# A change to a kernel

A Trainium2 kernel in raw Bass. Each change is traced through the code before it is run; then its result is given, and at the end why.

## The kernel

This version passes the check below. Parts that the changes do not touch are left out, as marked.

~~~python
import concourse.bass as bass
from concourse import mybir
from contextlib import ExitStack
def adaln_moe_program(nc, x, wqkvT, bias, woT, routerT, gate_up, down, cond, wmod,
                      rope, consts, token_ids, out):
    FP32, BF16, FP16 = mybir.dt.float32, mybir.dt.bfloat16, mybir.dt.float16
    I32, U32 = mybir.dt.int32, mybir.dt.uint32
    ACT, ALU, AX = mybir.ActivationFunctionType, mybir.AluOpType, mybir.AxisListType
    B, S, H = x.shape
    P = 128
    TPB = S // P
    HC = H // P
    NH = 16
    D = H // NH
    E, _, GU = gate_up.shape
    I = GU // 2
    K = 8
    CAP = 128
    TOK = B * S
    SLOTS = E * CAP
    ROW = H + 4
    NACC = 4
    ACCROWS = TOK + CAP
    EW = HC * (GU + 1) + H
    EARLY = 32
    GRP = 8
    SCALE = 1.0 / float(D) ** 0.5
    EPS = 1e-5
    FAR = -3.0e38
    BIGSLOT = 2 * SLOTS
    slot_rows = nc.dram_tensor("slot_rows", [SLOTS, ROW], FP32, kind="Internal").ap()
    sums = [nc.dram_tensor(f"sum{a}", [ACCROWS, H], FP32, kind="Internal").ap() for a in range(NACC)]
    mod_dram = nc.dram_tensor("mod_rows", [B, 6 * H], FP32, kind="Internal").ap()
    ctx = ExitStack()
    with ctx:
        def sb(name, shape, dt=FP32):
            return ctx.enter_context(nc.sbuf_tensor(name, shape, dt))
        def sem(name):
            return ctx.enter_context(nc.semaphore(name))
        arena = sb("arena", [P, E * EW])
# ... lines 41 to 49 left out
        NXE = 8
        stage = sb("stage", [P, NXE * (ROW + 5) + 2 * HC * CAP + 6 * I + 2 * CAP + NACC * H])
        def region(whole, at, limit):
            cur = [at]
            def take(shape, dt=FP32, parts=P):
                n = 1
                for d in shape:
                    n *= d
                w = n * (2 if dt in (BF16, FP16) else 4) // 4
                v = whole[0:parts, cur[0]:cur[0] + w]
                cur[0] += w
                assert cur[0] <= limit
                v = v if dt == FP32 else v.bitcast(dt)
                names = "abcde"[:len(shape)]
                if len(shape) == 1:
                    return v
                return v.rearrange("p (" + " ".join(names) + ") -> p " + " ".join(names), **dict(zip(names, shape)))
            return take
# ... lines 68 to 73 left out
        hidT = ffn([2, CAP], parts=I)
        gatew = ffn([NXE])
        meta = ffn([NXE, 4])
        ye = ffn([NACC, H])
        SC = TPB * S - P
        scratch = region(arena, EARLY * EW, E * EW)
        probT = scratch([2, 4 * SC])
        v_aug = scratch([TPB, NH, 32])
        qT = scratch([NH // 2, S], FP16)
        kT = scratch([NH // 2, S], FP16)
        h1T = scratch([HC, S])
        xn = scratch([TPB, H])
        rope1 = scratch([TPB, 2 * H])
        rope2 = scratch([2 * H])
        q_split = scratch([TPB, NH, 4, D], FP16)
        k_split = scratch([TPB, NH, 4, D], FP16)
        att_sb = scratch([2, 512])
        att_tok = scratch([TPB, H])
        attT = scratch([HC, S])
        wqkv_sb = scratch([HC, 3 * H])
        wo_sb = scratch([HC, H])
        modB = scratch([B, 3 * H])
        h2T = scratch([HC, S])
        mod_sb = scratch([6 * H], parts=B)
        before = region(arena, EARLY * EW, EARLY * EW + 2 * 4 * SC)
        wmod_sb = before([HC, 6 * H])
        at = EARLY * EW + 2 * 4 * SC + TPB * NH * 32
        before = region(arena, at, at + NH * S)
        bias_p = before([3, P], BF16, parts=4 * H // P)
        at += NH * S // 2 + HC * S + TPB * H + (TPB + 1) * 2 * H + TPB * NH * 4 * D
        before = region(arena, at, at + 8 * H)
        bias_f = before([2, P], parts=4 * H // P)
        at += 2 * 512
        before = region(arena, at, at + 4 * H)
        mod_t = before([2, 2, H], parts=B)
        early = region(stage, 0, stage.shape[1])
        rope_sb = sb("rope_sb", [P, TPB, 2, D])
        sent = early([TPB, ROW])
        sent_idx = early([TPB, K], U32)
        ident16 = early([P], FP16)
        identb = early([P], BF16)
        maskb = early([P], BF16)
        maskTb = early([P], BF16)
        prefixb = early([P], BF16)
        onesb = sb("onesb", [P, P], BF16)[:, :]
        pickb = early([NH, P], BF16)
        ones3 = early([P], BF16, parts=3)
        bias3 = early([4 * H], BF16, parts=3)
        condT = sb("condT", [P, 4, HC, B])
        modT = sb("modT", [P, 4, B])
        stats = sb("stats", [P, B * TPB, 6])
        mv1 = sb("mv1", [P, B * TPB, 2])
        rs1 = sb("rs1", [P, 4, B * TPB])
        mv2 = sb("mv2", [P, TPB, 2])
        rs2 = sb("rs2", [P, 4, TPB])
        rmax = sb("rmax", [P, TPB, NH])
        negr = early([TPB, NH])
        neg2 = early([TPB, 2, 4, NH], BF16)
        negT = early([S], BF16)
        rden = sb("rden", [P, TPB, NH])
        logit = early([TPB, E])
        logit_rep = early([TPB, E])
        top8 = sb("top8", [P, TPB, K])
        exp8 = sb("exp8", [P, TPB, K])
        sum8 = sb("sum8", [P, TPB])
        sel = early([TPB, E], BF16)
        seen = early([TPB + 1, E], BF16)
        code = early([2, TPB, E])
        code8 = sb("code8", [P, TPB, K])
        slot_idx = sb("slot_idx", [P, TPB, K], U32)
        bank = [ctx.enter_context(nc.psum_tensor(f"bank{i}", [P, 512], FP32)) for i in range(8)]
        bank16 = [b[:, :].bitcast(FP16) for b in bank]
        bankb = [b[:, :].bitcast(BF16) for b in bank]
        s_c = sem("consts_loaded")
# ... lines 148 to 156 left out
        s_ew = sem("early_experts_loaded")
# ... lines 158 to 187 left out
        a_kT = sem("kT_ready")
        p_s1 = sem("scores_for_max")
        v_max = sem("max_taken")
        v_neg = sem("neg_max_split")
# ... lines 192 to 195 left out
        p_pv = sem("pv_done")
# ... lines 197 to 202 left out
        v_x2 = sem("x2_variance")
# ... lines 204 to 206 left out
        a_h2T = sem("h2T_ready")
        p_log = sem("logits_in_bank")
        v_top = sem("top8_ready")
        a_sum = sem("sum8_ready")
        v_sel = sem("picks_ready")
        p_cum = sem("ranks_in_bank")
        v_ones = sem("ones_ready")
        v_rank = sem("ranks_bank_free")
        v_slot = sem("slots_ready")
        g_sent = sem("rows_moved")
        g_free = sem("rows_free")
        g_scat = sem("rows_scattered")
        g_rcol = sem("router_columns")
        xe_ld = [sem(f"slot_rows_loaded{j}") for j in range(NXE)]
        v_meta = sem("meta_copied")
        p_xeT = sem("xeT_in_bank")
        a_xeT = sem("xeT_ready")
        p_gu = sem("gate_up_in_bank")
        a_tg = sem("tanh_gate_ready")
        a_w = sem("gate_weight_ready")
        v_hid = sem("hidden_ready")
        p_hidT = sem("hiddenT_in_bank")
        a_hidT = sem("hiddenT_ready")
        p_ye = sem("expert_out_in_bank")
        v_ye = sem("expert_out_ready")
        added = [sem(f"added{a}") for a in range(NACC)]
        sum_ld = [[sem(f"sums_loaded{a}_{b}") for b in range(B)] for a in range(NACC)]
        v_out = sem("out_ready")
        s_out = sem("out_stored")
        groups = [[par + 8 * half + 2 * i for i in range(4)] for par in range(2) for half in range(2)]
        row0 = [64 * (g // 2) for g in range(4)]
        part = arena[:, 0:NACC * B * TPB * H].rearrange("p (a b t h) -> p a b t h", a=NACC, b=B, t=TPB)
        def sum_of(e):
            return e % NACC
        def adds_before(e, a):
            return sum(1 for n in range(e) if sum_of(n) == a)
        ALL = range(TPB)
        chunks = [(g, 0, 4, 0) for g in range(4)] + [(g, i0, 2, 1) for g in range(4) for i0 in (0, 2)]
        def back_bank(what, alt):
            return bank[{"attT": (6, 3), "o": (7, 1), "h2T": (0, 2), "router": (7, 1)}[what][alt]]
        def tiles(ts):
            return slice(ts[0], ts[-1] + 1)
        def rope_part(t, n):
            return (rope1[:, t, n * H:(n + 1) * H].rearrange("p (h o d) -> p h o d", h=NH, o=1)
                    .broadcast_to([P, NH, 2, D]))
        block = ctx.enter_context(nc.Block())
        def linker(eng, chain):
            n = [0]
            def link(ins):
                n[0] += 1
                ins.then_inc(chain, 1)
                eng.wait_ge(chain, n[0])
            def clear():
                eng.sem_clear(chain)
                n[0] = 0
            return link, clear
        @block.sync
        def _(sp):
# ... lines 265 to 281 left out
            sp.dma_start(router_sb[:, :, :], routerT.rearrange("(k p) n -> p k n", p=P)).then_inc(s_w2, 16)
            def load_experts(e0, n, s):
                some = bass.ds(e0, n)
                for k in range(HC):
                    sp.dma_start(expert_w[:, some, k * (GU + 1):k * (GU + 1) + GU],
                                 gate_up[some, k * P:(k + 1) * P, :].rearrange("e p f -> p e f")).then_inc(s, 16)
                sp.dma_start(expert_w[0:I, some, HC * (GU + 1):EW],
                             down[some, :, :].rearrange("e i h -> i e h")).then_inc(s, 16)
            sp.wait_ge(s_zero, 1)
            def fill_slots(n):
                sp.dma_start(slot_rows[n * 1024:(n + 1) * 1024, :].rearrange("(e c) r -> c e r", c=CAP),
                             zero_row[:, None, :].broadcast_to([P, 8, ROW])).then_inc(s_fill, 16)
            for n in range(2):
                fill_slots(n)
            sp.wait_ge(v_mod, 1)
            sp.dma_start(mod_dram[:, 2 * H:], mod_sb[:, 2 * H:]).then_inc(s_md, 16)
            sp.wait_ge(s_md, 16)
            sp.dma_start(modB, mod_dram[None, :, 2 * H:5 * H].broadcast_to([P, B, 3 * H])).then_inc(s_mb, 16)
            sp.dma_start(gbB[:, :, :], mod_dram[None, :, 5 * H:6 * H].broadcast_to([P, B, H])).then_inc(s_mb, 16)
            for n in range(2, 8):
                fill_slots(n)
            for a in range(NACC):
                sp.dma_start(sums[a].rearrange("(n p) h -> p n h", p=P),
                             zero_row[:, None, 0:H].broadcast_to([P, ACCROWS // P, H])).then_inc(s_fill, 16)
            for e0 in range(0, EARLY, GRP):
                load_experts(e0, GRP, s_ew)
            sp.wait_ge(v_slot, B * TPB)
            load_experts(EARLY, GRP, s_lw[0])
            sp.wait_ge(g_scat, 16 * K * B * TPB)
            def load_slots(i, j, first):
                e = GRP * i + j
                if not first:
                    sp.wait_ge(v_meta, e - GRP + 1)
                    sp.wait_ge(p_xeT, e - GRP + 1)
                sp.dma_start(xe[:, j, :], slot_rows.rearrange("(e c) r -> c e r", c=CAP)[:, e, :]).then_inc(xe_ld[j], 16)
            for j in range(GRP):
                load_slots(0, j, True)
            def load_eight(i, s, first_expert, every):
                for j in range(GRP):
                    load_slots(i, j, False)
                    if s is not None and j % every == 0:
                        load_experts(first_expert + 2 * j // every, 2, s)
            load_eight(1, s_lw[1], EARLY + GRP, 2)
            with sp.Fori(2, 6) as i:
                load_eight(i, s_lw[2], EARLY + GRP + 4 * i, 4)
# ... lines 327 to 339 left out
        def _(pool):
            link, clear = linker(pool, gch)
            nc.gpsimd.memset(ones3, 1.0)
            pool.wait_ge(s_bias, 16)
            link(nc.gpsimd.tensor_copy(bias_p[:, 0, :], bias_f[:, 0, :]))
            link(nc.gpsimd.tensor_tensor(bias_f[:, 1, :], bias_f[:, 0, :], bias_p[:, 0, :], ALU.subtract))
            link(nc.gpsimd.tensor_copy(bias_p[:, 1, :], bias_f[:, 1, :]))
            link(nc.gpsimd.tensor_tensor(bias_f[:, 0, :], bias_f[:, 1, :], bias_p[:, 1, :], ALU.subtract))
            nc.gpsimd.tensor_copy(bias_p[:, 2, :], bias_f[:, 0, :]).then_inc(g_bias, 1)
            link(nc.gpsimd.memset(zero_row[:, :], 0.0))
            pool.wait_ge(s_c, 48)
            nc.gpsimd.tensor_copy(zero_row[:, H + 2:H + 3].bitcast(I32), tok[:, B * TPB:B * TPB + 1]).then_inc(s_zero, 1)
            def fresh_rows(b):
                nc.gpsimd.memset(rows[:, :, H + 3:H + 4], 0.0)
                nc.gpsimd.tensor_copy(rows[:, :, H + 2:H + 3].bitcast(I32),
                                      tok[:, TPB * b:TPB * (b + 1)].rearrange("p (t o) -> p t o", o=1)).then_inc(g_free, 1)
            fresh_rows(0)
            nc.gpsimd.tensor_copy(ident16, ident)
            nc.gpsimd.memset(v_aug, 0.0).then_inc(g_zv, 1)
            pool.wait_ge(g_zv, 1)
            nc.gpsimd.memset(v_aug[:, :, :, D:D + 1], 1.0)
            nc.gpsimd.tensor_copy(identb, ident)
            nc.gpsimd.tensor_copy(maskb, cst[:, P:2 * P]).then_inc(g_csts, 1)
            nc.gpsimd.tensor_copy(maskTb, cst[:, 2 * P:3 * P])
            nc.gpsimd.tensor_copy(prefixb, cst[:, 3 * P:4 * P])
            nc.gpsimd.tensor_copy(pickb[:, :, :], cst[:, 4 * P:4 * P + NH, None].broadcast_to([P, NH, P])).then_inc(g_csts, 1)
            pool.wait_ge(s_w2, 32)
            def router_columns(e0, e1):
                for k in range(HC):
                    c = k * (GU + 1) + GU
                    nc.gpsimd.tensor_copy(expert_w[:, e0:e1, c:c + 1],
                                          router_sb[:, k, e0:e1].rearrange("p (e o) -> p e o", o=1)).then_inc(g_rcol, 1)
            router_columns(0, EARLY)
            pool.wait_ge(s_fill, 16 * (8 + NACC))
            def scatter(b):
                src, idx = rows, slot_idx
                pool.wait_ge(g_free, b + 1)
                if b < B - 1:
                    pool.wait_ge(v_slot, TPB * (b + 1))
                    nc.gpsimd.tensor_copy(sent_idx[:, :, :], slot_idx[:, :, :])
                    nc.gpsimd.tensor_copy(sent[:, :, :], rows[:, :, :]).then_inc(g_sent, 1)
                    pool.wait_ge(g_sent, b + 1)
                    fresh_rows(b + 1)
                    src, idx = sent, sent_idx
                for t in range(TPB):
                    pool.wait_ge(v_slot, TPB * b + t + 1)
                    for k in range(K):
                        pool.indirect_dma_start(
                            slot_rows, bass.IndirectOffsetOnAxis(ap=idx[:, t, k:k + 1], axis=0),
                            src[:, t, :], None, bounds_check=SLOTS - 1, oob_is_err=False).then_inc(g_scat, 16)
            for b in range(B):
                scatter(b)
                pool.wait_ge(g_scat, 16 * K * (b + 1) * TPB)
            router_columns(EARLY, E)
            def add_expert(e):
                a, j = sum_of(e), e % GRP
                pool.wait_ge(v_ye, e + 1)
                if adds_before(e, a):
                    pool.wait_ge(added[a], 16 * adds_before(e, a))
                pool.indirect_dma_start(
                    sums[a], bass.IndirectOffsetOnAxis(ap=meta[:, j, 2:3].bitcast(U32), axis=0),
                    ye[:, j % NACC, :], None, bounds_check=ACCROWS - 1, oob_is_err=True,
                    compute_op=ALU.add).then_inc(added[a], 16)
            for e in range(E):
                add_expert(e)
        @block.scalar
        def _(act):
# ... lines 407 to 410 left out
            def rstd_guess(rs):
                link(nc.scalar.activation(rs[:, 1, :], rs[:, 0, :], ACT.Ln))
                return nc.scalar.activation(rs[:, 2, :], rs[:, 1, :], ACT.Exp, scale=-0.5)
# ... lines 414 to 416 left out
            def front(it):
                act.wait_ge(p_xnT, it + 1)
                for k in range(HC):
                    nc.scalar.activation(h1T[:, k, :], bank[3][:, k * S:(k + 1) * S], ACT.Identity,
                                         bias=modT[:, k, bass.ts(it, 1)], scale=modT[:, 2 + k, bass.ts(it, 1)]).then_inc(a_h1T, 1)
            def high(it, t):
                act.wait_ge(v_rope, TPB * it + t + 1)
                nc.scalar.activation(q_split[:, t, :, 0:2, :], rope_part(t, 0), ACT.Copy).then_inc(a_hi, 1)
                nc.scalar.activation(k_split[:, t, :, 0::2, :], rope_part(t, 1), ACT.Copy).then_inc(a_hi, 1)
            def softmax(b, it):
                n = 0
                for g in range(4):
                    if g >= 2:
                        act.wait_ge(p_pv, 4 * b + g - 1)
                    for part in range(3):
                        act.wait_ge(p_s2, 12 * b + n + 1)
# ... lines 433 to 437 left out
                    if g >= 2:
                        half = g - 2
                        act.wait_ge(p_pv, 4 * b + 2 * half + 2)
                        nc.scalar.activation(att_sb[:, half, :], bank[7][:, :], ACT.Copy).then_inc(a_att, 1)
            def v_copy(it):
                act.wait_ge(p_qkv, TPB * (it + 1))
                nc.scalar.activation(v_aug[:, :, :, 0:D], bank[3][:, :].rearrange("p (t h d) -> p t h d", t=TPB, h=NH),
                                     ACT.Copy).then_inc(a_vaug, 1)
            def k_copy(it, t):
                act.wait_ge(p_qkT, 4 * it + 2 * t + 2)
                src = bank16[(0, 3)[t]].rearrange("p (g q) -> p g q", q=P)
                nc.scalar.activation(kT[:, :, t * P:(t + 1) * P], src, ACT.Copy).then_inc(a_kT, 1)
            def att_copy(ts, n, alt):
                act.wait_ge(p_attT, n)
                q = slice(ts[0] * P, (ts[-1] + 1) * P)
                nc.scalar.activation(attT[:, :, q], back_bank("attT", alt)[:, :].rearrange("p (k q) -> p k q", k=HC)[:, :, q],
                                     ACT.Copy).then_inc(a_attT, 1)
            def rstd(ts, n):
                act.wait_ge(v_x2, n)
                rstd_guess(rs2[:, :, tiles(ts)]).then_inc(a_rs2, 1)
            def h2_copy(ts, n, alt):
                act.wait_ge(p_h2T, n)
                q = slice(ts[0] * P, (ts[-1] + 1) * P)
                nc.scalar.activation(h2T[:, :, q], back_bank("h2T", alt)[:, :].rearrange("p (k q) -> p k q", k=HC)[:, :, q],
                                     ACT.Copy).then_inc(a_h2T, 1)
            def exp_sums(ts, n):
                act.wait_ge(v_top, n)
                for t in ts:
                    nc.scalar.activation(exp8[:, t, :], top8[:, t, :], ACT.Exp, bias=rows[:, t, H:H + 1],
                                         accum_out=sum8[:, t:t + 1]).then_inc(a_sum, 1)
            def negs(it):
                act.wait_ge(p_negT, it + 1)
                nc.scalar.activation(negT, bankb[0][:, 0:S], ACT.Copy).then_inc(a_negT, 1)
            front(0)
            act.wait_ge(v_var1, 2)
# ... lines 473 to 476 left out
            for n in range(1, 3):
                nc.scalar.activation(mod_sb[:, n * 512:(n + 1) * 512], bank[5 + n][0:B, :], ACT.Copy).then_inc(a_mod, 1)
            act.wait_ge(g_csts, 1)
            v_copy(0)
# ... lines 481 to 513 left out
            def expert_steps(i, j, first, last):
                s = GRP * i + j
                if not last:
                    act.wait_ge(p_xeT, s + 1)
                    if not (first and j < 2):
                        act.wait_ge(p_gu, s - 1)
                    nc.scalar.activation(xeT[:, j % 2, :], bank[j % 2][:, 0:HC * CAP], ACT.Copy).then_inc(a_xeT, 1)
                if not (first and j < 1) and not (last and j > 0):
                    q = (j - 1) % GRP
                    act.wait_ge(p_gu, s)
                    act.wait_ge(v_meta, s)
                    if not (first and j < 3):
                        act.wait_ge(v_hid, s - 2)
                    nc.scalar.activation(tanhg[:, q % 2, :], bank[2 + q % 2][:, 0:I], ACT.Tanh, scale=0.5).then_inc(a_tg, 1)
                    if not first:
                        act.wait_ge(v_ye, s - GRP + (j == 0))
                    nc.scalar.activation(gatew[:, q:q + 1], bank[2 + q % 2][:, GU:GU + 1], ACT.Exp,
                                         bias=meta[:, q, 0:1]).then_inc(a_w, 1)
                if not (first and j < 2) and not (last and j > 1):
                    q = (j - 2) % GRP
                    act.wait_ge(p_hidT, s - 1)
                    if not (first and j < 4):
                        act.wait_ge(p_ye, s - 3)
                    nc.scalar.activation(hidT[:, q % 2, :], bank[4 + q % 2][0:I, 0:CAP], ACT.Copy).then_inc(a_hidT, 1)
            for j in range(GRP):
                expert_steps(0, j, True, False)
# ... lines 540 to 545 left out
        def _(pe):
            mm = nc.tensor.matmul
            def keep_warm(n, idle=bank[0]):
                for _ in range(n):
                    mm(idle[:, :], onesb, onesb[:, None, :].broadcast_to([P, 4, P]), start=True, stop=True)
# ... lines 551 to 554 left out
            for n in range(4):
                for k in range(HC):
                    last = mm(bank[4][:, n * B:(n + 1) * B], wmod_sb[:, k, n * P:(n + 1) * P], condT[:, 3, k, :],
                              start=k == 0, stop=k == HC - 1)
            last.then_inc(p_modT, 1)
            keep_warm(6)
            pe.wait_ge(s_c, 48)
            def mod_rows():
                pe.wait_ge(s_m, 16)
                for n in range(1, 3):
                    for k in range(HC):
                        last = mm(bank[5 + n][0:B, :], condT[:, 3, k, :], wmod_sb[:, k, n * 512:(n + 1) * 512],
                                  start=k == 0, stop=k == HC - 1)
                last.then_inc(p_mod, 1)
            def front(it):
                if not isinstance(it, int) or it > 0:
                    pe.wait_ge(a_kT, TPB * it)
                pe.wait_ge(v_xn, it + 1)
                for t in range(TPB):
                    for k in range(HC):
                        last = nc.tensor.transpose(bank[3][:, k * S + t * P:k * S + (t + 1) * P],
                                                   xn[:, t, k * P:(k + 1) * P], ident)
                last.then_inc(p_xnT, 1)
            def qkv(it, t, what=(0, 1)):
                pe.wait_ge(a_h1T, HC * (it + 1))
                for n in what:
                    dst, c0, c1 = ((bank[1 + t][:, :], 0, 2 * H), (bank[3][:, t * H:(t + 1) * H], 2 * H, 3 * H))[n]
                    for k in range(HC):
                        mm(dst, h1T[:, k, t * P:(t + 1) * P], wqkv_sb[:, k, c0:c1], start=k == 0, stop=False)
                    last = mm(dst, ones3, bias3[:, c0:c1], start=False, stop=True)
                if 1 in what:
                    last.then_inc(p_qkv, 1)
            def split_transposes(it, t):
                pe.wait_ge(v_split, TPB * it + t + 1)
                if t == 1:
                    pe.wait_ge(a_vaug, it + 1)
                for src, bk in ((q_split, (1, 2)[t]), (k_split, (0, 3)[t])):
                    flat = src[:, t, :, :, :].rearrange("p h a c -> p (h a c)")
                    for g in range(NH // 2):
                        last = nc.tensor.transpose(bank16[bk][:, g * P:(g + 1) * P], flat[:, g * P:(g + 1) * P], ident16)
                    last.then_inc(p_qkT, 1)
            def scores_for_max(it, n0, n1, b):
                for n in range(n0, n1):
                    g, i0, nh, qt = chunks[n]
                    if n in (0, 4):
                        pe.wait_ge(v_qT, TPB * it + qt + 1)
                        pe.wait_ge(a_kT, TPB * it + qt + 1)
                    r = slice(row0[g], row0[g] + 64)
                    heads = groups[g][i0:i0 + nh]
                    bk = bank[4 + n % 3]
                    if n >= 3:
                        pe.wait_ge(v_max, 12 * it + n - 2)
                    elif b is None and n == 2:
                        pe.wait_ge(a_mod, 2)
                    w = (qt + 1) * P
                    view = bk[:, 0:len(heads) * w].rearrange("p (h k) -> p h k", k=w)
                    mm(view[:, :, w - P:w], identb, maskb[:, None, :].broadcast_to([P, len(heads), P]),
                       start=True, stop=False, skip_group_check=True)
                    for i, h in enumerate(heads):
                        last = mm(view[:, i, :], qT[r, h // 2, qt * P:(qt + 1) * P], kT[r, h // 2, 0:w],
                                  start=False, stop=i == len(heads) - 1, skip_group_check=True)
                    last.then_inc(p_s1, 1)
            def neg_transposes(it):
                pe.wait_ge(v_neg, it + 1)
                for t in range(TPB):
                    last = nc.tensor.transpose(bankb[0][:, t * P:(t + 1) * P],
                                               neg2[:, t, :, :, :].rearrange("p a c h -> p (a c h)"), identb)
                last.then_inc(p_negT, 1)
            def attend(b):
                pe.wait_ge(a_negT, b + 1)
                n = 0
                def pv(g):
                    if g == 0:
                        pe.wait_ge(v_rank, b + 1)
                    pe.wait_ge(a_exp, 12 * b + 3 * g + 3)
                    if g == 2:
                        pe.wait_ge(a_att, 2 * b + 1)
                    for kt in range(TPB):
                        for i, h in enumerate(groups[g]):
                            c = (g % 2) * S
                            src = (probT[:, g % 2, i * S:(i + 1) * S] if kt == 0 else
                                   probT[:, g % 2, 4 * S + i * P:4 * S + (i + 1) * P])
                            last = mm(bank[7][32 * i:32 * i + 32, c + kt * P:c + S], v_aug[:, kt, h, :], src,
                                      start=kt == 0, stop=kt == TPB - 1, skip_group_check=True)
                    last.then_inc(p_pv, 1)
                for g in range(4):
                    r = slice(row0[g], row0[g] + 64)
                    rn = slice(row0[g], row0[g] + 32)
                    for heads, kt in ((groups[g][0:2], 0), (groups[g][2:4], 0), (groups[g], 1)):
                        bk = bank[4 + n % 3]
                        if n >= 3:
                            pe.wait_ge(a_exp, 12 * b + n - 2)
                        w = (TPB - kt) * P
                        view = bk[:, 0:len(heads) * w].rearrange("p (h q) -> p h q", q=w)
                        mm(view[:, :, 0:P], identb, maskTb[:, None, :].broadcast_to([P, len(heads), P]),
                           start=True, stop=False, skip_group_check=True)
                        for i, h in enumerate(heads):
                            mm(view[:, i, :], kT[r, h // 2, kt * P:(kt + 1) * P], qT[r, h // 2, kt * P:S],
                               start=False, stop=False, skip_group_check=True)
                            last = mm(view[:, i, :], pickb[rn, h, :], negT[rn, kt * P:S],
                                      start=False, stop=i == len(heads) - 1, skip_group_check=True)
                        last.then_inc(p_s2, 1)
                        n += 1
                    if g > 0:
                        pv(g - 1)
                pv(3)
            def att_transposes(b):
                pe.wait_ge(a_att, 2 * b + 2)
                for t in range(TPB):
                    for g in range(4):
                        last = nc.tensor.transpose(bank[4 + t][:, g * P:(g + 1) * P],
                                                   att_sb[:, g // 2, (g % 2) * S + t * P:(g % 2) * S + (t + 1) * P], ident)
                    last.then_inc(p_attq, 1)
            def out_transposes(b, ts, alt):
                for t in ts:
                    pe.wait_ge(v_att, TPB * b + t + 1)
                    for k in range(HC):
                        last = nc.tensor.transpose(back_bank("attT", alt)[:, k * S + t * P:k * S + (t + 1) * P],
                                                   att_tok[:, t, k * P:(k + 1) * P], ident)
                last.then_inc(p_attT, 1)
            def o_proj(ts, n, alt):
                pe.wait_ge(a_attT, n)
                for t in ts:
                    dst = back_bank("o", alt)[:, t * H:(t + 1) * H]
                    for k in range(HC):
                        mm(dst, attT[:, k, t * P:(t + 1) * P], wo_sb[:, k, :], start=k == 0, stop=False)
                    last = mm(dst, ones3, bias3[:, 3 * H:4 * H], start=False, stop=True)
                last.then_inc(p_o, 1)
            def h2_transposes(ts, n, alt):
                pe.wait_ge(v_h2, n)
                for t in ts:
                    for k in range(HC):
                        last = nc.tensor.transpose(back_bank("h2T", alt)[:, k * S + t * P:k * S + (t + 1) * P],
                                                   rows[:, t, k * P:(k + 1) * P], ident)
                last.then_inc(p_h2T, 1)
            def router(ts, n, alt):
                pe.wait_ge(a_h2T, n)
                for t in ts:
                    for k in range(HC):
                        last = mm(back_bank("router", alt)[:, t * E:(t + 1) * E], h2T[:, k, t * P:(t + 1) * P],
                                  router_sb[:, k, :], start=k == 0, stop=k == HC - 1)
                last.then_inc(p_log, 1)
            def ranks(ts, n, alt):
                pe.wait_ge(v_sel, n)
                for t in ts:
                    dst = back_bank("router", alt)[:, 256 + t * E:256 + (t + 1) * E]
                    mm(dst, prefixb, sel[:, t, :], start=True, stop=False)
                    last = mm(dst, onesb, seen[:, t, :], start=False, stop=True)
                last.then_inc(p_cum, 1)
# ... lines 704 to 756 left out
            with pe.Fori(1, B - 1) as it:
                one_round(it, True)
            one_round(B - 1, False)
            attend(B - 1)
            att_transposes(B - 1)
            for t in ALL:
                out_transposes(B - 1, (t,), t)
                o_proj((t,), B + t, t)
            for t in ALL:
                keep_warm(4)
                h2_transposes((t,), B + t, t)
                router((t,), B + t, t)
                ranks((t,), B + t, t)
            pe.wait_ge(v_slot, TPB * B)
            pe.wait_ge(g_scat, 16 * K * B * TPB)
            keep_warm(7)
            pe.wait_ge(g_rcol, HC)
            pe.wait_ge(s_ew, 16 * 3 * EARLY // GRP)
            def expert_steps(i, j, first, last_):
                s = GRP * i + j
                if not last_:
                    pe.wait_ge(xe_ld[j], 16 * i + 16)
                    if not (first and j < 2):
                        pe.wait_ge(a_xeT, s - 1)
                    for k in range(HC):
                        last = nc.tensor.transpose(bank[j % 2][:, k * CAP:(k + 1) * CAP], xe[:, j, k * P:(k + 1) * P], ident)
                    last.then_inc(p_xeT, 1)
                if not (first and j < 1) and not (last_ and j > 0):
                    q = (j - 1) % GRP
                    pe.wait_ge(a_xeT, s)
                    if not (first and j < 3):
                        pe.wait_ge(v_hid, s - 2)
                        pe.wait_ge(a_w, s - 2)
                    for k in range(HC):
                        last = mm(bank[2 + q % 2][:, 0:GU + 1], xeT[:, q % 2, k * CAP:(k + 1) * CAP],
                                  expert_w[:, s - 1, k * (GU + 1):(k + 1) * (GU + 1)], start=k == 0, stop=k == HC - 1)
                    last.then_inc(p_gu, 1)
                if not (first and j < 2) and not (last_ and j > 1):
                    q = (j - 2) % GRP
                    pe.wait_ge(v_hid, s - 1)
                    if not (first and j < 4):
                        pe.wait_ge(a_hidT, s - 3)
                    nc.tensor.transpose(bank[4 + q % 2][0:I, 0:CAP], hid[:, q % 2, :], ident).then_inc(p_hidT, 1)
                if not (first and j < 3):
                    q = (j - 3) % GRP
                    pe.wait_ge(a_hidT, s - 2)
                    if not (first and j < 5):
                        pe.wait_ge(v_ye, s - 4)
                    mm(bank[6 + q % 2][:, 0:H], hidT[:, q % 2, :], expert_w[0:I, s - 3, HC * (GU + 1):EW],
                       start=True, stop=True).then_inc(p_ye, 1)
# ... lines 807 to 825 left out
        def _(dve):
            link, clear = linker(dve, vch)
            V = nc.vector
# ... lines 829 to 832 left out
            def statistics(n0, n1):
                for n in range(n0, n1):
                    link(V.bn_stats(stats[:, n, :], x_sb[:, n, :]))
                for n in range(n0, n1):
                    link(V.bn_aggr(mv1[:, n, :], stats[:, n, :]))
                V.tensor_scalar(rs1[:, 0, n0:n1], mv1[:, n0:n1, 1], EPS, None, ALU.add).then_inc(v_var1, 1)
            def refine(rs):
                link(V.scalar_tensor_tensor(rs[:, 1, :], rs[:, 2, :], -0.5, rs[:, 2, :], ALU.mult, ALU.mult))
                link(V.tensor_tensor(rs[:, 1, :], rs[:, 1, :], rs[:, 0, :], ALU.mult))
                link(V.scalar_tensor_tensor(rs[:, 3, :], rs[:, 1, :], 1.5, rs[:, 2, :], ALU.add, ALU.mult))
# ... lines 843 to 858 left out
            def normalise(it):
                for t in range(TPB):
                    n = TPB * it + t
                    ins = V.tensor_scalar(xn[:, t, :], x_sb[:, n, :], mv1[:, n, 0:1], rs1[:, 3, bass.ts(n, 1)],
                                          ALU.subtract, ALU.mult)
                    if t == TPB - 1:
                        ins.then_inc(v_xn, 1)
                    else:
                        link(ins)
# ... lines 868 to 882 left out
            def low(it, t):
                dve.wait_ge(a_hi, 2 * (TPB * it + t + 1))
                link(V.tensor_tensor(q_split[:, t, :, 2:4, :], rope_part(t, 0), q_split[:, t, :, 0:2, :], ALU.subtract))
                V.tensor_tensor(k_split[:, t, :, 1::2, :], rope_part(t, 1), k_split[:, t, :, 0::2, :],
                                ALU.subtract).then_inc(v_split, 1)
            def q_copy(it, t):
                dve.wait_ge(p_qkT, 4 * it + 2 * t + 1)
                src = bank16[(1, 2)[t]].rearrange("p (g q) -> p g q", q=P)
                V.tensor_copy(qT[:, :, t * P:(t + 1) * P], src).then_inc(v_qT, 1)
            def maxima(it, n0, n1):
                for n in range(n0, n1):
                    g, i0, nh, qt = chunks[n]
                    par, half = g // 2, g % 2
                    dve.wait_ge(p_s1, 12 * it + n + 1)
                    w = (qt + 1) * P
                    src = bank[4 + n % 3][:, 0:nh * w].rearrange("p (h k) -> p h k", k=w)
                    h0 = par + 8 * half + 2 * i0
                    V.tensor_reduce(rmax[:, qt, h0:h0 + 2 * nh - 1:2], src, AX.X, ALU.max).then_inc(v_max, 1)
            def split_maxima(it):
                dve.wait_ge(v_max, 12 * (it + 1))
                neg = negr[:, :, None, :].broadcast_to([P, TPB, 2, NH])
                link(V.tensor_scalar(negr[:, :, :], rmax[:, :, :], -1.0, None, ALU.mult))
                link(V.tensor_copy(neg2[:, :, :, 0, :], neg))
                V.tensor_tensor(neg2[:, :, :, 1, :], neg, neg2[:, :, :, 0, :], ALU.subtract).then_inc(v_neg, 1)
            def attention_out(b):
                for t in range(TPB):
                    dve.wait_ge(p_attq, TPB * b + t + 1)
                    src = bank[4 + t][:, :].rearrange("p (m c) -> p m c", c=32)
                    link(V.reciprocal(rden[:, t, :], src[:, :, D]))
                    dst = att_tok[:, t, :].rearrange("p (m par d) -> p par m d", par=2, d=D)
                    V.tensor_tensor(dst, src[:, :, 0:D].rearrange("p (par m) d -> p par m d", par=2),
                                    rden[:, t, :].rearrange("p (par m o) -> p par m o", par=2, o=1).broadcast_to([P, 2, NH // 2, D]),
                                    ALU.mult).then_inc(v_att, 1)
            def residual(b, ts, n, alt):
# ... lines 917 to 925 left out
                for t in ts:
                    link(V.bn_aggr(mv2[:, t, :], stats[:, t, :]))
                V.tensor_scalar(rs2[:, 0, for_all], mv2[:, for_all, 1], EPS, None, ALU.add).then_inc(v_x2, 1)
            def hidden_rows(b, ts, n):
                a = tiles(ts)
# ... lines 931 to 938 left out
            def picks(ts, n, alt):
                a = tiles(ts)
                dve.wait_ge(p_log, n)
                link(V.tensor_copy(logit[:, a, :], back_bank("router", alt)[:, 0:TPB * E].rearrange("p (t e) -> p t e", t=TPB)[:, a, :]))
                for t in ts:
# ... lines 944 to 971 left out
            def n_chain():
                return chain_count[0]
            chain_count = [0]
            plain_link, plain_clear = link, clear
            def link(ins):
                chain_count[0] += 1
                plain_link(ins)
            def clear():
                chain_count[0] = 0
                plain_clear()
            r2 = rope2.rearrange("p (t h) -> p t h", t=TPB)
            def mrow(b, n, ts):
                return modB[:, bass.ts(b, 1), n * H:(n + 1) * H].broadcast_to([P, len(ts), H])
            normalise(0)
            V.memset(seen[:, :, :], 0.0).then_inc(v_rank, 1)
            dve.wait_ge(v_rank, 1)
            link(V.memset(neg2[:, :, :, :, :], 0.0))
            dve.wait_ge(s_c, 48)
            dve.wait_ge(s_x, 16)
            statistics(TPB, 2 * TPB)
            dve.wait_ge(a_rs1, 2)
            refine(rs1[:, :, TPB:2 * TPB])
            rope_tile(0, 0)
            rope_tile(0, 1)
            low(0, 0)
            low(0, 1)
# ... lines 998 to 1043 left out
            def expert_steps(i, j, first, last_):
                s = GRP * i + j
                if not last_:
                    dve.wait_ge(xe_ld[j], 16 * i + 16)
                    if not first:
                        dve.wait_ge(added[j % NACC], 16 * (2 * i - 1 + j // NACC))
                    V.tensor_copy(meta[:, j, 0:3], xe[:, j, H:H + 3]).then_inc(v_meta, 1)
                if not (first and j < 1) and not (last_ and j > 0):
                    q = (j - 1) % GRP
                    gu = bank[2 + q % 2]
                    dve.wait_ge(a_w, s)
                    if not (first and j < 3):
                        dve.wait_ge(p_hidT, s - 2)
                    link(V.scalar_tensor_tensor(hid0[:, q % 2, :], tanhg[:, q % 2, :], 1.0, gu[:, 0:I], ALU.add, ALU.mult))
                    V.scalar_tensor_tensor(hid[:, q % 2, :], hid0[:, q % 2, :], 0.5, gu[:, I:GU],
                                           ALU.mult, ALU.mult).then_inc(v_hid, 1)
                if not (first and j < 3):
                    q = (j - 3) % GRP
                    dve.wait_ge(p_ye, s - 2)
                    dve.wait_ge(a_w, s - 2)
                    if not (first and j < 3 + NACC):
                        dve.wait_ge(added[q % NACC], 16 * (2 * i + (-1 if j < 3 else (j - 3) // NACC)))
                    V.tensor_scalar(ye[:, q % NACC, :], bank[6 + q % 2][:, 0:H], gatew[:, q:q + 1], meta[:, q, 1:2],
                                    ALU.mult, ALU.mult).then_inc(v_ye, 1)
# ... lines 1068 to 1075 left out
            def add_sum(b, a):
                dve.wait_ge(sum_ld[a][b], 16)
                return V.tensor_tensor(part[:, 0, b, :, :], part[:, 0, b, :, :], part[:, a, b, :, :], ALU.add)
            def gated(b):
                s0 = part[:, 0, b, :, :]
                ts = slice(TPB * b, TPB * b + TPB)
                link(V.tensor_tensor(s0, s0, gbB[:, b:b + 1, :].broadcast_to([P, TPB, H]), ALU.mult))
                return V.tensor_tensor(x_sb[:, ts, :], x_sb[:, ts, :], s0, ALU.add)
# ... lines 1084 to 1095 left out
def kernel(**inputs):
# ... lines 1097 to 1101 left out
    B, S, H = a["attn_x"].shape
    D, P, E, CAP = 16, 128, a["ffn_router_weight"].shape[0], 128
    half = D // 2
    inv = (1.0 / np.float32(10000.0) ** (np.arange(half, dtype=f32) / f32(half))).astype(f32)
    ang = np.arange(S, dtype=f32)[:, None] * inv[None, :]
    cos = np.repeat(np.cos(ang), 2, axis=-1)
    sin = np.repeat(np.sin(ang), 2, axis=-1)
    sin[:, 0::2] *= -1
    rope = np.stack([cos, sin], 1).astype(f32)
    r = np.arange(P)
    consts = np.concatenate([
        np.eye(P),
        np.where(r[None, :] <= r[:, None], 0.0, -1e30),
        np.where(r[None, :] >= r[:, None], 0.0, -1e30),
        r[:, None] <= r[None, :],
        (r[:, None] % 64 % 16 == np.arange(16)[None, :]) & (r[:, None] % 64 < 32),
        np.broadcast_to(2 * E * CAP + 1 - CAP * np.arange(E), (P, E)),
    ], 1).astype(f32)
    token_ids = (r[:, None] + P * np.arange(B * S // P + 1)[None, :]).astype(np.int32)
    arrays = {
        "x": a["attn_x"],
        "wqkvT": np.ascontiguousarray(np.concatenate([a["attn_Wq"], a["attn_Wk"], a["attn_Wv"]], 0).T),
        "bias": np.concatenate([a["attn_bq"], a["attn_bk"], a["attn_bv"], a["attn_bo"]]).reshape(-1, P),
        "woT": np.ascontiguousarray(a["attn_Wo"].T),
        "routerT": np.ascontiguousarray(a["ffn_router_weight"].T),
        "gate_up": a["ffn_gate_up_proj"],
        "down": a["ffn_down_proj"],
        "cond": np.ascontiguousarray(a["c"].T.reshape(H // P, P, B).transpose(1, 0, 2)),
        "wmod": a["wmod"],
        "rope": rope,
# ... lines 1132 to 1135 left out
    args = [nc.dram_tensor(f"in_{n}", v.shape, mybir.dt.from_np(v.dtype), kind="ExternalInput").ap()
            for n, v in arrays.items()]
    args.append(nc.dram_tensor("out_y", (B, S, H), mybir.dt.float32, kind="ExternalOutput").ap())
# ... lines 1139 to 1142 left out
~~~

## The check

Each version is built for the chip and then run in the instruction-level simulator with its race detector on. The run must end, and the outputs must be finite and agree with the reference within bounds. A version can fail by a data race, a semaphore race, a deadlock, NaN or inf, wrong values, a read of memory that it has not written, or a refusal by the build. The simulator fills memory that was never written with NaN and refuses most reads of bytes that still belong to an earlier tile.

## Change 1, to the kernel above

~~~diff
--- before.py
+++ after.py
@@ -80,7 +80,6 @@
         probT = scratch([2, 4 * SC])
         v_aug = scratch([TPB, NH, 32])
         qT = scratch([NH // 2, S], FP16)
-        kT = scratch([NH // 2, S], FP16)
         h1T = scratch([HC, S])
         xn = scratch([TPB, H])
         rope1 = scratch([TPB, 2 * H])
@@ -98,9 +97,9 @@
         before = region(arena, EARLY * EW, EARLY * EW + 2 * 4 * SC)
         wmod_sb = before([HC, 6 * H])
         at = EARLY * EW + 2 * 4 * SC + TPB * NH * 32
-        before = region(arena, at, at + NH * S)
+        before = region(arena, at, at + NH * S // 4)
         bias_p = before([3, P], BF16, parts=4 * H // P)
-        at += NH * S // 2 + HC * S + TPB * H + (TPB + 1) * 2 * H + TPB * NH * 4 * D
+        at += NH * S // 4 + HC * S + TPB * H + (TPB + 1) * 2 * H + TPB * NH * 4 * D
         before = region(arena, at, at + 8 * H)
         bias_f = before([2, P], parts=4 * H // P)
         at += 2 * 512
@@ -108,6 +107,7 @@
         mod_t = before([2, 2, H], parts=B)
         early = region(stage, 0, stage.shape[1])
         rope_sb = sb("rope_sb", [P, TPB, 2, D])
+        kz = sb("kz", [P, NH, S], FP16)
         sent = early([TPB, ROW])
         sent_idx = early([TPB, K], U32)
         ident16 = early([P], FP16)
@@ -128,7 +128,7 @@
         rs2 = sb("rs2", [P, 4, TPB])
         rmax = sb("rmax", [P, TPB, NH])
         negr = early([TPB, NH])
-        neg2 = early([TPB, 2, 4, NH], BF16)
+        neg2 = early([TPB, P // NH, NH], BF16)
         negT = early([S], BF16)
         rden = sb("rden", [P, TPB, NH])
         logit = early([TPB, E])
@@ -234,7 +234,6 @@
         v_out = sem("out_ready")
         s_out = sem("out_stored")
         groups = [[par + 8 * half + 2 * i for i in range(4)] for par in range(2) for half in range(2)]
-        row0 = [64 * (g // 2) for g in range(4)]
         part = arena[:, 0:NACC * B * TPB * H].rearrange("p (a b t h) -> p a b t h", a=NACC, b=B, t=TPB)
         def sum_of(e):
             return e % NACC
@@ -303,8 +302,15 @@
             for a in range(NACC):
                 sp.dma_start(sums[a].rearrange("(n p) h -> p n h", p=P),
                              zero_row[:, None, 0:H].broadcast_to([P, ACCROWS // P, H])).then_inc(s_fill, 16)
-            for e0 in range(0, EARLY, GRP):
-                load_experts(e0, GRP, s_ew)
+            for n in range(EARLY // 4):
+                round_, step = 1 + n // 3, n % 3
+                if step == 0:
+                    sp.wait_ge(p_pv, 4 * round_ + 4)
+                elif step == 1:
+                    sp.wait_ge(v_x2, round_ + 1)
+                else:
+                    sp.wait_ge(p_log, round_ + 1)
+                load_experts(4 * n, 4, s_ew)
             sp.wait_ge(v_slot, B * TPB)
             load_experts(EARLY, GRP, s_lw[0])
             sp.wait_ge(g_scat, 16 * K * B * TPB)
@@ -354,6 +360,7 @@
                 nc.gpsimd.tensor_copy(rows[:, :, H + 2:H + 3].bitcast(I32),
                                       tok[:, TPB * b:TPB * (b + 1)].rearrange("p (t o) -> p t o", o=1)).then_inc(g_free, 1)
             fresh_rows(0)
+            nc.gpsimd.memset(kz[:, :, :], 0.0)
             nc.gpsimd.tensor_copy(ident16, ident)
             nc.gpsimd.memset(v_aug, 0.0).then_inc(g_zv, 1)
             pool.wait_ge(g_zv, 1)
@@ -384,6 +391,9 @@
                 for t in range(TPB):
                     pool.wait_ge(v_slot, TPB * b + t + 1)
                     for k in range(K):
+                        issued = K * (TPB * b + t) + k
+                        if 1 < issued < K * TPB * (B - 1):
+                            pool.wait_ge(g_scat, 16 * (issued - 1))
                         pool.indirect_dma_start(
                             slot_rows, bass.IndirectOffsetOnAxis(ap=idx[:, t, k:k + 1], axis=0),
                             src[:, t, :], None, bounds_check=SLOTS - 1, oob_is_err=False).then_inc(g_scat, 16)
@@ -446,7 +456,9 @@
             def k_copy(it, t):
                 act.wait_ge(p_qkT, 4 * it + 2 * t + 2)
                 src = bank16[(0, 3)[t]].rearrange("p (g q) -> p g q", q=P)
-                nc.scalar.activation(kT[:, :, t * P:(t + 1) * P], src, ACT.Copy).then_inc(a_kT, 1)
+                for half in range(2):
+                    r = slice(64 * half, 64 * half + 64)
+                    nc.scalar.activation(kz[r, half::2, t * P:(t + 1) * P], src[r, :, :], ACT.Copy).then_inc(a_kT, 1)
             def att_copy(ts, n, alt):
                 act.wait_ge(p_attT, n)
                 q = slice(ts[0] * P, (ts[-1] + 1) * P)
@@ -568,7 +580,7 @@
                 last.then_inc(p_mod, 1)
             def front(it):
                 if not isinstance(it, int) or it > 0:
-                    pe.wait_ge(a_kT, TPB * it)
+                    pe.wait_ge(a_kT, 2 * TPB * it)
                 pe.wait_ge(v_xn, it + 1)
                 for t in range(TPB):
                     for k in range(HC):
@@ -598,8 +610,7 @@
                     g, i0, nh, qt = chunks[n]
                     if n in (0, 4):
                         pe.wait_ge(v_qT, TPB * it + qt + 1)
-                        pe.wait_ge(a_kT, TPB * it + qt + 1)
-                    r = slice(row0[g], row0[g] + 64)
+                        pe.wait_ge(a_kT, 2 * (TPB * it + qt + 1))
                     heads = groups[g][i0:i0 + nh]
                     bk = bank[4 + n % 3]
                     if n >= 3:
@@ -611,14 +622,14 @@
                     mm(view[:, :, w - P:w], identb, maskb[:, None, :].broadcast_to([P, len(heads), P]),
                        start=True, stop=False, skip_group_check=True)
                     for i, h in enumerate(heads):
-                        last = mm(view[:, i, :], qT[r, h // 2, qt * P:(qt + 1) * P], kT[r, h // 2, 0:w],
+                        last = mm(view[:, i, :], qT[:, h // 2, qt * P:(qt + 1) * P], kz[:, h, 0:w],
                                   start=False, stop=i == len(heads) - 1, skip_group_check=True)
                     last.then_inc(p_s1, 1)
             def neg_transposes(it):
                 pe.wait_ge(v_neg, it + 1)
                 for t in range(TPB):
                     last = nc.tensor.transpose(bankb[0][:, t * P:(t + 1) * P],
-                                               neg2[:, t, :, :, :].rearrange("p a c h -> p (a c h)"), identb)
+                                               neg2[:, t, :, :].rearrange("p c h -> p (c h)"), identb)
                 last.then_inc(p_negT, 1)
             def attend(b):
                 pe.wait_ge(a_negT, b + 1)
@@ -638,8 +649,6 @@
                                       start=kt == 0, stop=kt == TPB - 1, skip_group_check=True)
                     last.then_inc(p_pv, 1)
                 for g in range(4):
-                    r = slice(row0[g], row0[g] + 64)
-                    rn = slice(row0[g], row0[g] + 32)
                     for heads, kt in ((groups[g][0:2], 0), (groups[g][2:4], 0), (groups[g], 1)):
                         bk = bank[4 + n % 3]
                         if n >= 3:
@@ -649,9 +658,9 @@
                         mm(view[:, :, 0:P], identb, maskTb[:, None, :].broadcast_to([P, len(heads), P]),
                            start=True, stop=False, skip_group_check=True)
                         for i, h in enumerate(heads):
-                            mm(view[:, i, :], kT[r, h // 2, kt * P:(kt + 1) * P], qT[r, h // 2, kt * P:S],
+                            mm(view[:, i, :], kz[:, h, kt * P:(kt + 1) * P], qT[:, h // 2, kt * P:S],
                                start=False, stop=False, skip_group_check=True)
-                            last = mm(view[:, i, :], pickb[rn, h, :], negT[rn, kt * P:S],
+                            last = mm(view[:, i, :], pickb[:, h, :], negT[:, kt * P:S],
                                       start=False, stop=i == len(heads) - 1, skip_group_check=True)
                         last.then_inc(p_s2, 1)
                         n += 1
@@ -771,7 +780,7 @@
             pe.wait_ge(g_scat, 16 * K * B * TPB)
             keep_warm(7)
             pe.wait_ge(g_rcol, HC)
-            pe.wait_ge(s_ew, 16 * 3 * EARLY // GRP)
+            pe.wait_ge(s_ew, 16 * 3 * EARLY // 4)
             def expert_steps(i, j, first, last_):
                 s = GRP * i + j
                 if not last_:
@@ -900,10 +909,9 @@
                     V.tensor_reduce(rmax[:, qt, h0:h0 + 2 * nh - 1:2], src, AX.X, ALU.max).then_inc(v_max, 1)
             def split_maxima(it):
                 dve.wait_ge(v_max, 12 * (it + 1))
-                neg = negr[:, :, None, :].broadcast_to([P, TPB, 2, NH])
                 link(V.tensor_scalar(negr[:, :, :], rmax[:, :, :], -1.0, None, ALU.mult))
-                link(V.tensor_copy(neg2[:, :, :, 0, :], neg))
-                V.tensor_tensor(neg2[:, :, :, 1, :], neg, neg2[:, :, :, 0, :], ALU.subtract).then_inc(v_neg, 1)
+                link(V.tensor_copy(neg2[:, :, 0, :], negr[:, :, :]))
+                V.tensor_tensor(neg2[:, :, 1, :], negr[:, :, :], neg2[:, :, 0, :], ALU.subtract).then_inc(v_neg, 1)
             def attention_out(b):
                 for t in range(TPB):
                     dve.wait_ge(p_attq, TPB * b + t + 1)
@@ -985,7 +993,7 @@
             normalise(0)
             V.memset(seen[:, :, :], 0.0).then_inc(v_rank, 1)
             dve.wait_ge(v_rank, 1)
-            link(V.memset(neg2[:, :, :, :, :], 0.0))
+            link(V.memset(neg2[:, :, :, :], 0.0))
             dve.wait_ge(s_c, 48)
             dve.wait_ge(s_x, 16)
             statistics(TPB, 2 * TPB)
@@ -1114,7 +1122,7 @@
         np.where(r[None, :] <= r[:, None], 0.0, -1e30),
         np.where(r[None, :] >= r[:, None], 0.0, -1e30),
         r[:, None] <= r[None, :],
-        (r[:, None] % 64 % 16 == np.arange(16)[None, :]) & (r[:, None] % 64 < 32),
+        (r[:, None] % 16 == np.arange(16)[None, :]) & (r[:, None] < 32),
         np.broadcast_to(2 * E * CAP + 1 - CAP * np.arange(E), (P, E)),
     ], 1).astype(f32)
     token_ids = (r[:, None] + P * np.arange(B * S // P + 1)[None, :]).astype(np.int32)
~~~

### Trace

1. The hunks, in order:
   - `kT` leaves `scratch`.
   - The `bias_p` region limit becomes `NH * S // 4`, and `at` advances by that amount.
   - A new SBUF tensor `kz` [P, NH, S] FP16 appears.
   - `neg2` becomes [TPB, P // NH, NH]. `row0` goes.
   - SP loads the early experts in 8 loads of 4, gated on `p_pv`, `v_x2`, `p_log`; the total is counted on `s_ew`.
   - Pool gains `memset(kz)`, and `scatter` gains a wait on `g_scat` before most indirect DMAs.
   - `k_copy` writes `kz` in two halves with two `a_kT` increments; PE's two `a_kT` waits double.
   - Score matmuls use 128 rows; `pickb` and `negT` use 128 rows.
   - The `s_ew` wait uses `EARLY // 4`.
   - `split_maxima`, the `neg2` memset and the host pick constant change.

2. Sizes. `D = 16` and `NH = 16` give H=256 and HC=2. Pairs such as `(0, 3)[t]` give TPB=2, S=256. `fill_slots` covers 8*1024 slots, so E=64. B is not printed as a number.

3. Does the aliasing still line up without `kT`? `probT` takes 2*4*384 = 3072 words and `v_aug` 1024, so `at` is the start of `qT` (1024 words = 16*256/4). `bias_p` needs 192 words and sits inside `qT`. The next `at` adds 1024 + 512 (`h1T`) + 512 (`xn`) + 1536 (`rope1`, `rope2`) + 2048 (both splits) and lands on `att_sb`, as `bias_f` needs. A further 1024 lands on `att_tok`, and `mod_t` fills `att_tok` plus `attT`. All offsets agree.

4. Space. `kz` costs 16*256*2 = 8192 bytes per partition. The arena size depends on I, which is not printed, and lines 41 to 49 hold other tensors, so the total cannot be formed. `neg2` stays at 256 elements in `early`. No refusal follows from the printed lines.

5. Does `kz` hold the right heads? `groups` gives heads of parity `g // 2`; the old read was rows 64*parity, index `h // 2`. The copy `kz[r, half::2, ...]` from `src[r, :, :]` puts index m at head 2m+half in rows 64*half. For head 5, rows 64..127 get m=2, which is `kT[64:128, 2]`. The other 64 rows stay zero, so the 128-row product against `qT[:, h // 2]` equals the old 64-row one. Shapes on both sides are [64, 8, 128]; ACT may read PSUM and write SBUF.

6. Is `memset(kz)` ordered before the copies? Pool issues it before `ident16`, `v_aug` and the `maskb` copy carrying `g_csts`. ACT runs `act.wait_ge(g_csts, 1)` before `v_copy(0)`. Each Q7 core takes its instructions first in, first out, and the memset and the `maskb` copy both cover all partitions, so completion of the later one on every core follows the memset. The order of `k_copy(0, ...)` relative to `v_copy(0)` on ACT is in left-out lines, but its source needs split transposes, and those for t=1 wait for `a_vaug`. For t=0, PE's `ident16` use also needs a Pool signal that is not printed. PE reads the zero rows only after `a_kT`.

7. `a_kT` counts. Each `k_copy` gives 2. For it=0, qt=0 the wait is 2; qt=1 waits for 4. For it=3 it is 14 and 16. `front(it)` waits `2 * TPB * it` = 4*it, all copies of earlier rounds. Reuse of `kz` has the same readers and writer as `kT`; its order sits in `one_round`, which is left out.

8. Negated maxima. The flattened column is c*16+h, so after the transpose rows 0..15 are the high part, 16..31 the low part, and 32..127 zero from the linked memset. The constant `(r % 16 == h) & (r < 32)` picks rows h and 16+h. The sum is the same value as before. `neg2[:, :, 0, :]` and `negr` are both [P, 2, 16], and the links order write and read. All 128 rows of `negT` are written by ACT from the transpose. Closed.

9. SP gates. n=0..7 gives rounds 1,1,1,2,2,2,3,3. The last gates are `p_pv >= 16` and `v_x2 >= 4`. `attend` adds 4 to `p_pv` per batch, so the 16 needs B of at least 4; the final tiles add further to `v_x2`. B is unprinted, but with B=4 both are met in the last batch. Nothing printed in those rounds waits for an early expert. `s_ew` gets 8*3*16 = 384, and PE waits 16*3*32//4 = 384, a full total. No cycle shows.

10. The throttle in `scatter`. The lines are `issued = K * (TPB * b + t) + k` and `pool.wait_ge(g_scat, 16 * (issued - 1))`, each DMA ending `.then_inc(g_scat, 16)`. With B=4 the bound is 48.
    - issued=0 and 1: no wait, so two DMAs are in flight.
    - issued=2: wait for 16, while DMAs 0 and 1 can together give 32.
    - issued=3: wait for 32, with DMAs 1 and 2 possibly in flight.
    - issued=16, after the round total of 256: wait for 240, already met. issued=17 waits for 256, also met. issued=18 waits for 272, again with two outstanding. issued=47 waits for 736.
    
    There is no deadlock: one fewer than the number issued always arrives.

11. Can different increments meet that wait? At issued=2, the value 16 can come from DMA 0, from DMA 1, or from some engines of each. The Trainium skill, on DMA bandwidth and descriptors, states that 16 engines each post their own +1, that DMAs are not ordered by sharing a queue, and that two DMAs in flight on one semaphore can fill each other's count. So this wait names no particular DMA. Nothing printed orders DMA 0 against DMA 1 before it.

12. Do the printed unchanged waits contain the same shape? `g_scat` was waited for only at `16 * K * (b + 1) * TPB`, when all issued DMAs are counted. `added[a]` is serialised: each add waits for all previous ones. `xe_ld[j]` is one semaphore per slot, `sum_ld` one per load, `s_lw` is split in three, and `s_fill` and `s_ew` are waited for at full totals. The intermediate `g_scat` wait is therefore a new kind: an ambiguous partial count on a shared DMA semaphore.

13. Does harmlessness excuse it? The wait only limits outstanding DMAs; `sent` and `sent_idx` are still protected by the full total after each `scatter(b)`. Data would be right. The race detector, however, covers waits that different increments can meet, whatever they guard. It would miss this only if it treated DMAs of one Pool queue as finishing in order.

14. Weighing. The attention rewrite, aliases, counts and expert gates trace clean, with unprinted B, the space total and `one_round` left as small risks. The `g_scat` partial wait is first met at issued=2 of batch 0, on every schedule with two scatters outstanding. The forecast is a semaphore race there.

Verdict before the run: it fails with a semaphore race (chance of passing: 31 in 100).

### Result

The version failed with a semaphore race.

~~~text
SemaphoreRace: Pool (I-503) waits for semaphore $173 rows_scattered >= 16, which can be met by Pool (I-497) (incremented it to 16) and also by Pool (I-500) (incremented it to 32): on hardware the wait may pass after either.
~~~

## Trying a fix

Steps 10 to 12 found this: Pool I-503 is the wait for 16 on `g_scat` (`rows_scattered`) at issued=2, and I-497 and I-500 are scatters 0 and 1. The repair must count every issued scatter yet keep two in flight; waiting before each even one does both.

~~~diff
--- before.py
+++ after.py
@@ -393,6 +393,6 @@
                     for k in range(K):
                         issued = K * (TPB * b + t) + k
-                        if 1 < issued < K * TPB * (B - 1):
-                            pool.wait_ge(g_scat, 16 * (issued - 1))
+                        if 1 < issued < K * TPB * (B - 1) and issued % 2 == 0:
+                            pool.wait_ge(g_scat, 16 * issued)
                         pool.indirect_dma_start(
                             slot_rows, bass.IndirectOffsetOnAxis(ap=idx[:, t, k:k + 1], axis=0),
~~~

At issued=2 the wait is for 32, the sum of scatters 0 and 1; later increments are ordered after the wait. The same holds at every even number, at most two scatters stay outstanding, and round totals are unchanged. No cycle or space is added. The remaining risk is a second fault hidden so far: a left-out wait on `a_kT` with the old count, or the order of `memset(kz)` before the first `k_copy`. Chance of passing: 80 in 100.

The patched version passed the check.

The run confirms that waits for `16 * issued` at even numbers leave the detector nothing ambiguous, and that no second fault fails the check; no chip ran it. The patch cures the race but gives up the rolling pair: scatter 2 now waits for scatter 1 too. "must count every issued scatter" is false: one semaphore per slot would also do. "at most two scatters stay outstanding" fails in the last batch, which has no throttle. The `a_kT` risk was a guess at left-out lines.

## Why change 1 failed

A wait for at least a count is safe when each increment it did not count is ordered after the wait, or after the increments that it counted. At `issued` = 2 neither holds, since both scatters come before the wait and nothing orders one after the other. The Trainium skill's DMA page says the same: two DMAs in flight on one semaphore can fill each other's count. Before the change `g_scat` was waited for, in the printed lines, only at totals of all scatters issued.

On a chip the wait could pass early, but it guards no data: `sent` and `sent_idx` are rewritten only after the full total, which no partial mix can reach. The looser throttle may let more DMAs be outstanding; corruption does not follow from the printed code (not run).

The trace in hindsight. Steps 10 and 11 decided it, and they hold. Step 12 rightly set this wait apart from the full-total waits.

The numbers of step 10 recount: 16*15 = 240, 16*17 = 272, 16*46 = 736, and the loop `for b in range(B)` waits for `16 * K * (b + 1) * TPB` = 256 before `issued` reaches 16, so 240 is already met there.

Steps 6, 7 and 9 rested on left-out lines or an unprinted B. The patched version passes with those hunks kept, which settles them for this check, the space doubt of step 4 included.

To carry over. When a wait is added on a semaphore that several unordered DMAs increment, check that each increment it does not count is ordered after the wait, or after the increments that it counts. A wait for the total of all increments issued so far meets this, if the engine that issues them is the one that waits. A throttle that leaves two in flight can use one semaphore per slot, or a wait for the full total before each pair.
